# A change to a kernel

A Trainium2 kernel in raw Bass. Each change is traced through the code before it is run; then its result is given, and at the end why.

## The inputs

The reference program's inputs, by name, type and shape:

~~~text
L0_attn_x: float32 [8, 512, 256]
L0_attn_Wq: float32 [256, 1024]
L0_attn_Wk: float32 [256, 1024]
L0_attn_Wv: float32 [256, 1024]
L0_attn_W_pre_th: float32 [16, 16]
L0_attn_W_post_th: float32 [16, 16]
L0_attn_mem_k: float32 [16, 4, 64]
L0_attn_mem_v: float32 [16, 4, 64]
L0_attn_head_scale_params: float32 [1, 16, 1, 1]
L0_attn_Wg: float32 [256, 1024]
L0_attn_bg: float32 [1024]
L0_attn_Wo: float32 [1024, 256]
L0_ffn_cn_w1: float32 [256, 256]
L0_ffn_cn_b1: float32 [256]
L0_ffn_cn_w2: float32 [256, 128]
L0_ffn_cn_b2: float32 [128]
L0_ffn_cn_w3: float32 [128, 64]
L0_ffn_cn_b3: float32 [64]
L0_ffn_cn_w4: float32 [64, 1]
L0_ffn_cn_b4: float32 [1]
L0_ffn_gc_w1: float32 [256, 128]
L0_ffn_gc_b1: float32 [128]
L0_ffn_gc_w2: float32 [128, 64]
L0_ffn_gc_b2: float32 [64]
L0_ffn_gc_w3: float32 [64, 1]
L0_ffn_gc_b3: float32 [1]
L0_ffn_adaptive_range: float32 [1]
~~~

## The kernel

This version passes the check below. Parts that the changes do not touch are left out, as marked.

~~~python
import concourse.bass as bass
from concourse import mybir
import math
from contextlib import ExitStack
F32 = mybir.dt.float32
ALU = mybir.AluOpType
ACT = mybir.ActivationFunctionType
AX = mybir.AxisListType
B, N, D = 8, 512, 256
H, DH, MEM, TOPK = 16, 64, 4, 64
CYCLES = 3
P = 128
TPB = N // P
TILES = B * TPB
IG = 8
GPT = P // IG
GPB = N // IG
PAIRS = H // 2
# ... lines 19 to 35 stand in the diff
REDO_LAG = 4
FMAX = float(3.4028234663852886e38)
LN_EPS = 1e-5
QK_SCALE = 10.0
I32 = mybir.dt.int32
WINDOW = 16
TARGET = TOPK - 0.5
DAMP = 0.775
MASKED = -FMAX / 2
FIRST_TOP = TOPK // IG - 1
def normal_quantile(p):
    lo, hi = -9.0, 9.0
    for _ in range(60):
        mid = (lo + hi) / 2
        lo, hi = (mid, hi) if 0.5 * (1 + math.erf(mid / math.sqrt(2))) < p else (lo, mid)
    return lo
def aim(g):
# ... lines 53 to 60 left out
def ffn_phase(nc, tag, X, W, x_dram, out_dram, setup=None, ahead=(), reload=()):
    with ExitStack() as c:
        def sb(name, shape):
            return c.enter_context(nc.sbuf_tensor(f"{tag}_{name}", shape, F32))
        def sem(name):
            return c.enter_context(nc.semaphore(f"{tag}_{name}"))
# ... lines 67 to 107 left out
        NU = CYCLES * B
# ... lines 109 to 111 left out
        uses = [("x", 0), ("x", 1)]
        for k in range(STEPS):
            if k < NU:
                uses.append(("w1", k))
            if k + 2 < B:
                uses.append(("x", k + 2))
            if 0 <= k - (NU - 2) < B:
                uses.append(("back", k - (NU - 2)))
        uses += [("back", b) for b in range(STEPS - NU + 2, B)]
        place = {u: i for i, u in enumerate(uses)}
        def wide(*u):
            return wide_bank[place[u] % 2]
        def wide_free(pe, *u):
# ... lines 125 to 127 left out
            what, j = uses[i]
# ... lines 129 to 341 left out
        def _(act):
# ... lines 343 to 347 left out
            def context(h, piece):
                cols = slice(QUAD * h, QUAD * h + QUAD)
                dst, rows, w_bias, scale, func = ((g1, P, W.gc_b1, 1.0 / N, ACT.Gelu), (g2, 64, W.gc_b2, 1.0, ACT.Gelu),
                                                  (gth, P, W.gc_b3h, 0.5, ACT.Tanh))[piece]
                act.wait_ge(g_mm, 3 * h + piece + 1)
                nc.scalar.activation(dst[0:rows, cols], bank2[0:rows, 0:QUAD], func, bias=w_bias[0:rows, 0:1],
                                     scale=scale).then_inc(g_act, 1)
# ... lines 355 to 362 left out
            for k in range(STEPS):
# ... lines 364 to 367 left out
                if k < NU:
# ... lines 369 to 371 left out
                    for m in range(2):
                        act.wait_ge(w1_done, 2 * u + m + 1)
                        nc.scalar.activation(h1[u % 2][:, m, :], wide("w1", u)[:, m, :], ACT.Gelu,
                                             bias=W.cn_b1[:, m:m + 1]).then_inc(h1_ready, 1)
                if 0 <= k - 1 < NU:
# ... lines 377 to 380 left out
                    nc.scalar.activation(h2[u % 4][:, :], bank2[:, :], ACT.Gelu, bias=W.cn_b2[:, 0:1]).then_inc(h2_ready, 1)
                if 0 <= k - 2 < NU and k % 2:
# ... lines 383 to 386 left out
                    nc.scalar.activation(h3[pair % 2][:, :], bank3[:, :], ACT.Gelu, bias=W.cn_b3[:, 0:1]).then_inc(h3_ready, 1)
                if 0 <= k - 3 < NU and k % 2 == 0:
# ... lines 389 to 392 left out
                    nc.scalar.activation(tf[pair % 2][:, :, :], pair_out[:, :, :], ACT.Tanh, bias=W.cn_b4h[:, 0:1],
                                         scale=0.5).then_inc(tf_ready, 1)
# ... lines 395 to 400 left out
def place_weights(nc, ctx, W):
    def sb(name, shape):
        return ctx.enter_context(nc.sbuf_tensor(name, shape, F32))
    W.wide = {}
    W.cn_w3 = sb("cn_w3", [P, 64])
    W.cn_w4r = sb("cn_w4r", [P, P])
    W.cn_b1 = sb("cn_b1", [P, 2])
    W.cn_b2 = sb("cn_b2", [P, 1])
    W.cn_b3 = sb("cn_b3", [P, 1])
    W.cn_b4h = sb("cn_b4h", [P, 1])
    W.gc_w2 = sb("gc_w2", [P, 64])
    W.gc_w3r = sb("gc_w3r", [64, P])
    W.gc_b1 = sb("gc_b1", [P, 1])
    W.gc_b2 = sb("gc_b2", [64, 1])
    W.gc_b3h = sb("gc_b3h", [P, 1])
    W.sgn_ar07 = sb("sgn_ar07", [P, 1])
    W.sgn_ar03 = sb("sgn_ar03", [P, 1])
    W.sgn01 = sb("sgn01", [P, 1])
    W.ident = sb("ident", [P, P])
    W.neghalf = sb("neghalf", [P, 32])
    W.Wo = sb("Wo", [P, PAIRS, D])
    W.bgh = sb("bgh", [P, PAIRS])
    W.mixpre = sb("mixpre", [P, HALF])
    W.mixpost = sb("mixpost", [P, P])
    W.diagmask = sb("diagmask", [P, IG])
    W.half = sb("half", [P, 1])
    W.aim_first = sb("aim_first", [P, GPB])
    W.aim_slope = sb("aim_slope", [P, GPB])
    W.aim_base = sb("aim_base", [P, GPB])
    W.iotaM = sb("iotaM", [P, WINDOW])
    W.middle = sb("middle", [P, GPB])
    W.ones = sb("ones", [P, P])
    W.memkT = sb("memkT", [P, H, MEM])
def place_wide_weights(nc, ctx, W, tag, a):
    for name, shape in (("cn_w1", [P, 2, 256]), ("cn_w2", [P, 2, P]), ("gc_w1", [P, 2, P])):
        W.wide[name] = ctx.enter_context(nc.sbuf_tensor(f"{tag}_{name}", shape, F32))
    W.cn_w1, W.cn_w2, W.gc_w1 = (W.wide[n] for n in ("cn_w1", "cn_w2", "gc_w1"))
    return [(W.wide[n][:, :, :], a[n].rearrange("(k p) n -> p k n", p=P)) for n in ("cn_w1", "cn_w2", "gc_w1")]
class Setup:
    def __init__(self, nc, c, W, a, x1_dram):
        def tmp(name, shape):
            return c.enter_context(nc.sbuf_tensor(name, shape, F32))
        def sem(name):
            return c.enter_context(nc.semaphore(name))
        self.nc, self.W, self.x, self.x1_dram = nc, W, a["x"], x1_dram
# ... lines 446 to 507 left out
        for r in range(P // IG):
            rows = slice(IG * r, IG * r + IG)
            heads = r // QUARTER % 2 * IG
            self.second.append((self.wpre[rows, :], bcast(a["W_pre_th"], [[1, IG], [H, H]], heads)))
            self.second.append((self.wpost[rows, :], bcast(a["W_post_th"], [[1, IG], [H, H]], heads)))
            self.second.append((self.wrow[rows, :], bcast(a["W_pre_th"], [[H, IG], [1, H]], heads * H)))
# ... lines 514 to 527 left out
        nc, W = self.nc, self.W
# ... lines 529 to 541 left out
        nc, W = self.nc, self.W
# ... lines 543 to 558 left out
        nc, W, arc, sgn = self.nc, self.W, self.arc, self.sgn
# ... lines 560 to 572 left out
    def build_attention(self, dve):
        nc, W = self.nc, self.W
# ... lines 575 to 589 left out
        link(ts(W.bgh[:, :], self.bgc[:, :], 0.5, None, ALU.mult))
# ... lines 591 to 626 left out
def attention_phase(nc, W, token_weights, a, x_dram, out_dram, again):
    with ExitStack() as c:
        def sb(name, shape, dtype=F32):
            return c.enter_context(nc.sbuf_tensor(name, shape, dtype))
        def sem(name):
            return c.enter_context(nc.semaphore(name))
        Wq, Wk, Wv, Wg = token_weights
# ... lines 634 to 637 left out
        gate = [sb(f"gate{i}", [P, PAIRS, P]) for i in range(GBUFS)]
# ... lines 639 to 647 left out
        SC = sb("SC", [P, IG, J])
        raw = [sb(f"raw{i}", [P, 2, J]) for i in range(RAWS)]
        S = [sb(f"S{i}", [P, J]) for i in range(SBUFS)]
# ... lines 651 to 673 left out
        PT = [sb(f"PT{i}", [P, TPB, H, HALF]) for i in range(2)]
        PTtail = sb("PTtail", [MEM, H, IG])
        def bank(name):
            return c.enter_context(nc.psum_tensor(name, [P, 512], F32))
        bankD = c.enter_context(nc.psum_tensor("bankD", [P, 2, 512], F32))
# ... lines 679 to 686 left out
        raw_in = [sem(f"raw_in{i}") for i in range(RAWS)]
# ... lines 688 to 722 left out
        NT, NG, NU = TILES, TILES * GPT, 2 * TILES
        def half_width(u):
            return (u % (2 * TPB)) * HALF + HALF + MEM
# ... lines 726 to 729 left out
        def score_steps(u, q):
            w = half_width(u)
            cuts = [(0, w)] if w <= 512 else [(0, w // 2), (w // 2, w)]
            return [("s", u, q, lo, hi) for lo, hi in cuts]
        def score_all(u):
            return [s for q in range(4) for s in score_steps(u, q)]
        def two(what, j):
            return [(what, j, 0), (what, j, 1)]
        def values_at(t, g):
            if g == V1_AT and t % TPB == 1:
                return ("v", t)
            if g == 14 and t % TPB in ((1, 2) if V1_AT else (0, 1, 2)):
                return ("v", t + 1)
            if g == 14 and t == NT - 1:
                return ("w", t)
            return None
        def early_values(t, g):
            return t % TPB == 0 and g == V0_AT
        def slot(j):
            return j % (TPB + 1)
        def gates_turn(t):
            return GATES_AT[t % TPB]
        uses = [("xT", 0, 0)] + two("q", 0) + two("k", 0) + two("qT", 0) + two("kT", 0) + score_all(0)
        for t in range(NT):
            ahead = t + 1 < NT
            for g in range(0, GPT, 2):
# ... lines 756 to 780 stand in the diff
        assert len(place) == len(uses)
        before, last_use = {}, [0, 0]
        for i, u in enumerate(uses):
            banks = (0, 1) if u[0] == "s" else (u[2],)
            before[u] = max(last_use[d] for d in banks)
            for d in banks:
                last_use[d] = i + 1
        def pe_use(pe, u, emit):
            if before[u]:
                pe.wait_ge(D_read, before[u])
            emit().then_inc(D_full, 1)
        def act_use(act, u, emit):
            act.wait_ge(D_full, place[u] + 1)
            emit().then_inc(D_read, 1)
        def wait_read(eng, *u):
            eng.wait_ge(D_read, max(place[x] for x in u) + 1)
# ... lines 797 to 799 left out
            if n < 0:
                return 0
            return n // GPB * (GPB - FIRST_TOP) + max(n % GPB + 1 - FIRST_TOP, 0)
        def ranked_in(n0):
            return [n for n in (n0, n0 + 1) if 0 <= n < NG and is_ranked(n)]
        def ring(ns):
            return slice(ns[0] % RING, ns[-1] % RING + 1)
        def col(n):
            return slice(n % RING, n % RING + 1)
        def in_batch(ns):
            return slice(ns[0] % GPB, ns[-1] % GPB + 1)
        def parity(n):
            return n // GPB % 2
        def group(n):
            return slice(n % GPB, n % GPB + 1)
        @block.sync
# ... lines 816 to 821 stand in the diff
                pair, r = divmod(n, 2)
# ... lines 823 to 831 stand in the diff
                    sp.dma_start(out_dram[t * P:(t + 1) * P, :], xt[t % XBUFS][:, :]).then_inc(x_out, 16)
                if t >= 0 and n % GPT == 6 and t + XBUFS < NT:
                    sp.wait_ge(x_out, 16 * (t + 1))
                    sp.dma_start(xt[t % XBUFS][:, :], x_dram[(t + XBUFS) * P:(t + XBUFS + 1) * P, :]) \
                        .then_inc(x_in[t % XBUFS], 16)
            for t in range(NT - 3, NT):
                sp.wait_ge(x_added, t + 1)
                sp.dma_start(out_dram[t * P:(t + 1) * P, :], xt[t % XBUFS][:, :]).then_inc(x_out, 16)
            sp.wait_ge(x_out, 16 * NT)
        @block.tensor
        def _(pe):
            def xT(j):
                def emit():
                    for k in range(2):
                        last = nc.tensor.transpose(bankD[:, 0, k * P:(k + 1) * P], xn[:, k * P:(k + 1) * P], W.ident[:, :])
                    return last
                pe.wait_ge(xn_ready, j + 1)
                pe_use(pe, ("xT", j, 0), emit)
            def tokens(j, what, w, cols=slice(MEM, MEM + P), rows=P):
                wait_read(pe, ("xT", j, 0))
                if what in "vw":
                    pe.wait_ge(halo, j + 1)
                x = xnT[j % 2]
                for half in range(2):
                    def emit():
                        for k in range(2):
                            last = nc.tensor.matmul(bankD[0:rows, half, :], x[:, k, cols],
# ... lines 859 to 875 stand in the diff
                    def emit():
                        for q in range(4):
                            lo = (4 * half + q) * P
                            last = nc.tensor.transpose(bankD[:, half, q * P:(q + 1) * P], qk[:, i, lo:lo + P],
                                                       W.ident[:, :])
                        return last
                    pe_use(pe, (what, j, half), emit)
            def score(u, q):
                t, hh = divmod(u, 2)
                wait_read(pe, ("kT", t, 1))
                if u == 0:
                    pe.wait_ge(kmem, 2)
                for s in score_steps(u, q):
                    lo, hi = s[3:]
                    def emit():
                        for side_ in range(2):
                            for r in range(2):
                                rows, cols, pair = slice(64 * r, 64 * r + 64), slice(64 * side_, 64 * side_ + 64), 4 * side_ + q
                                last = nc.tensor.matmul(bankD[cols, r, 0:hi - lo],
                                                        QT[rows, pair, HALF * hh:HALF * hh + HALF], KT[rows, pair, lo:hi],
                                                        start=True, stop=True, skip_group_check=True)
                        return last
# ... lines 898 to 904 stand in the diff
                    if n0 // GPT >= 2:
                        pe.wait_ge(x_added, n0 // GPT - 1)
                    for part in range(2):
                        cols = slice(HALF * part, HALF * part + HALF)
                        nc.tensor.matmul(bankT[cols, P:P + MEM], W.mixpre[HALF:P, :], raw[pair % RAWS][HALF:P, part, 512:J],
                                         start=True, stop=True, skip_group_check=True)
                for part in range(2):
                    cols = slice(HALF * part, HALF * part + HALF)
                    for r in range(2):
                        rows, w = slice(HALF * r, HALF * r + HALF), wide(n0 + r)
                        last = nc.tensor.matmul(bankB[r][cols, 0:w], W.mixpre[rows, :], raw[pair % RAWS][rows, part, 0:w],
                                                start=True, stop=True, skip_group_check=True)
                last.then_inc(mixed, 1)
            def turn(n):
                t, g = divmod(n, GPT)
                pe.wait_ge(R_ready, n + 1)
# ... lines 921 to 933 left out
            def attend(u, pairs):
                t, hh = divmod(u, 2)
                if pairs[0] == 0:
# ... lines 937 to 940 left out
                    if hh:
                        wait_read(pe, ("w", t, 1) if t == NT - 1 else ("v", t + 1, 1))
# ... lines 943 to 945 left out
                for pair in pairs:
                    for jb in range(blocks):
                        for lo in range(2):
                            h = 2 * pair + lo
                            last = nc.tensor.matmul(bankM[64 * lo:64 * lo + 64, pair * HALF:(pair + 1) * HALF],
                                                    V[:, slot(t - blocks + 1 + jb), h * DH:(h + 1) * DH], PT[u % 2][:, jb, h, :],
                                                    start=jb == 0, stop=jb == blocks - 1, skip_group_check=True)
                    if hh:
                        for lo in range(2):
                            h = 2 * pair + lo
                            last = nc.tensor.matmul(
                                bankM[64 * lo:64 * lo + 64, (pair + 1) * HALF - IG:(pair + 1) * HALF],
# ... lines 958 to 961 left out
            def project(t):
# ... lines 963 to 967 left out
                for q in range(PAIRS):
                    last = nc.tensor.matmul(bankT[:, D:2 * D], gate[t % GBUFS][:, q, :], W.Wo[:, q, :], start=q == 0,
# ... lines 970 to 972 left out
            tokens(0, "q", Wq)
            tokens(0, "k", Wk)
            turn_qk(0, 0, "qT")
            turn_qk(0, 1, "kT")
            for q in range(4):
                score(0, q)
            for n0 in range(0, NG + LAG, 2):
                t, g = divmod(n0, GPT)
                live, ahead = n0 < NG, t + 1 < NT
                if live:
                    mix_pair(n0)
                    if g == 0 and ahead:
                        xT(t + 1)
                    if g == 2:
                        score(2 * t + 1, 0)
                    if g == 4:
# ... lines 989 to 1002 stand in the diff
                    turn(n0 + 1 - LAG)
                if live:
                    if g == 0 and ahead:
# ... lines 1006 to 1021 stand in the diff
                            tokens(j, "v", Wv, slice(0, P))
                        else:
                            tokens(j, "w", Wv, slice(P, P + MEM), MEM)
                if g == PROJECT_AT and 2 <= t < NT:
                    project(t - 2)
                if t and g % 8 < 6:
                    attend(2 * t - 2 + g // 8, ((0, 1, 2), (3, 4, 5), (6, 7))[g % 8 // 2])
            attend(NU - 1, range(PAIRS))
            project(NT - 2)
            project(NT - 1)
            pe.wait_ge(flagged, B)
            nc.tensor.matmul(bankB[0][:, 0:B], W.ones[:, :], flag[:, :], start=True, stop=True).then_inc(flag_sum, 1)
        @block.scalar
        def _(act):
            def xT(j):
                if j >= 2:
                    wait_read(act, ("g", j - 2, 1))
                act_use(act, ("xT", j, 0), lambda: nc.scalar.copy(
                    xnT[j % 2][:, :, MEM:MEM + P], bankD[:, 0, 0:D].rearrange("p (k n) -> p k n", k=2)))
            def project_qk(j, i, what):
# ... lines 1042 to 1045 left out
                for half in range(2):
                    cols = slice(half * 512, half * 512 + 512)
                    act.wait_ge(D_full, place[what, j, half] + 1)
                    ins = nc.scalar.activation(qksq[:, cols], bankD[:, half, :], ACT.Square)
                    if half:
                        ins.then_inc(sq_done, 1)
                    act_use(act, (what, j, half), lambda: nc.scalar.copy(qk[:, i, cols], bankD[:, half, :]))
            def values(j, what, rows=P):
                at = slot(j + (what == "w"))
                if j > TPB:
                    act.wait_ge(attended, 2 * ((j - TPB - 1) // TPB * TPB + TPB))
                for half in range(2):
                    act_use(act, (what, j, half), lambda: nc.scalar.copy(
                        V[0:rows, at, half * 512:half * 512 + 512], bankD[0:rows, half, :]))
            def memory_values(j):
                wait_read(act, ("v", j, 1))
                if j:
                    act.wait_ge(attended, 2 * j)
# ... lines 1064 to 1080 stand in the diff
                        QT[:, 4 * half:4 * half + 4, :].rearrange("p q (u i g) -> p (q u) i g", u=2, i=QUARTER),
                        bankD[:, half, :].rearrange("p (q g i) -> p q i g", q=8, i=QUARTER)))
            def kT(j):
                t = j % TPB
                for half in range(2):
                    act_use(act, ("kT", j, half), lambda: nc.scalar.copy(
                        KT[:, 4 * half:4 * half + 4, MEM + t * P:MEM + (t + 1) * P],
                        bankD[:, half, :].rearrange("p (q n) -> p q n", q=4)))
# ... lines 1089 to 1095 stand in the diff
            def evict(n):
                act.wait_ge(mixed, n // 2 + 1)
                if n >= SBUFS:
                    act.wait_ge(E_ready, n - SBUFS + 1)
                src = bankB[n % 2][:, 0:wide(n)]
                if is_ranked(n):
                    if is_wide(n):
                        nc.scalar.activation(S[n % SBUFS][:, 512:J], bankT[:, P:P + MEM], ACT.Identity,
                                             bias=W.aim_first[:, group(n)])
                    nc.scalar.activation(S[n % SBUFS][:, 0:wide(n)], src, ACT.Identity,
                                         bias=W.aim_first[:, group(n)]).then_inc(S_out, 1)
                else:
                    nc.scalar.copy(S[n % SBUFS][:, 0:wide(n)], src).then_inc(S_out, 1)
            def count_below(n):
                act.wait_ge(S_out, n + 1)
                if ranked_upto(n - 2):
                    act.wait_ge(below_done, ranked_upto(n - 2))
                w = group_width(n) - IG
                nc.scalar.activation(junk_first[n % 2][:, 0:w], S[n % SBUFS][:, 0:w], ACT.Sign, scale=-1.0,
                                     accum_out=below[:, col(n)]).then_inc(below_done, 1)
            def count_sides(n):
# ... lines 1117 to 1120 left out
                nc.scalar.activation(junk_side[n % 2][:, 0:w], S[n % SBUFS][:, 0:w], ACT.Sign,
                                     accum_out=signs[:, col(n)]).then_inc(signs_done, 1)
            def exp(n):
# ... lines 1124 to 1127 left out
                nc.scalar.activation(E[n % EBUFS][:, 0:w], S[n % SBUFS][:, 0:w], ACT.Exp, bias=nmax[:, col(n)]) \
# ... lines 1129 to 1144 left out
            project_qk(0, 0, "q")
            project_qk(0, 1, "k")
            qT(0)
            kT(0)
            for q in range(4):
                score(0, q)
            for n0 in range(0, NG + LAG, 2):
                t, g = divmod(n0, GPT)
                live, ahead = n0 < NG, t + 1 < NT
                if live:
                    evict(n0)
                    evict(n0 + 1)
                    if g == 0 and ahead:
                        xT(t + 1)
                    if g == 2:
                        score(2 * t + 1, 0)
                    if g == 4:
# ... lines 1162 to 1175 stand in the diff
                    count_sides(n)
                for n in (n0 - 2, n0 - 1):
                    if 0 <= n < NG:
                        exp(n)
                if n0 >= LAG:
                    out_PT(n0 - LAG)
                    out_PT(n0 + 1 - LAG)
                if live:
                    if g == 0 and ahead:
# ... lines 1185 to 1200 stand in the diff
                    if g == 14 and t % TPB == 0:
                        memory_values(t)
            act.wait_ge(mem_in, 16 * B)
        @block.gpsimd
        def _(pool):
            def ln_rstd(j):
                pool.wait_ge(xn_stats, j + 1)
                nc.gpsimd.tensor_tensor(rstd[:, :], mv[:, 1:2], W.neghalf[:, 0:1], ALU.pow).then_inc(xn_rstd, 1)
            def copy_halo(j):
                dst = xnT[j % 2][:, :, 0:MEM]
                if j >= 2:
                    wait_read(pool, ("v", j - 2, 1))
                if j == 0:
                    nc.gpsimd.memset(dst, 0.0).then_inc(halo, 1)
                else:
                    wait_read(pool, ("xT", j - 1, 0))
                    nc.gpsimd.tensor_copy(dst, xnT[1 - j % 2][:, :, P:P + MEM]).then_inc(halo, 1)
# ... lines 1218 to 1225 left out
            def mask(n):
                w = group_width(n)
                pool.wait_ge(S_out, n + 1)
                nc.gpsimd.tensor_tensor(S[n % SBUFS][:, w - IG:w], S[n % SBUFS][:, w - IG:w], W.diagmask[:, :],
# ... lines 1230 to 1249 left out
            for n0 in range(0, NG + LAG, 2):
                t, g = divmod(n0, GPT)
                live, ahead = n0 < NG, t + 1 < NT
# ... lines 1253 to 1277 left out
                if live and g == 8 and t + 2 < NT:
                    ln_rstd(t + 2)
        @block.vector
        def _(dve):
# ... lines 1282 to 1307 left out
            def gate_half(u):
                t, hh = divmod(u, 2)
                cols = slice(HALF * hh, HALF * hh + HALF)
                dve.wait_ge(attended, u + 1)
                wait_read(dve, ("g", t, 1))
                gated_ = gate[t % GBUFS][:, :, cols]
# ... lines 1314 to 1320 left out
            def row_max(n):
# ... lines 1322 to 1324 left out
                row = S[n % SBUFS][:, 0:group_width(n)]
# ... lines 1326 to 1331 left out
            def select_pair(n0):
# ... lines 1333 to 1335 left out
                if ranked:
# ... lines 1337 to 1348 left out
                    for n in ranked:
                        w = group_width(n)
                        at[n] = step(nc.vector.tensor_scalar(
                            near[n % 2][:, 0:w].bitcast(I32), S[n % SBUFS][:, 0:w].bitcast(I32), flip[:, col(n)], None,
# ... lines 1353 to 1376 left out
                for n in both:
# ... lines 1378 to 1385 left out
                    at[n] = step(nc.vector.scalar_tensor_tensor(
                        out=E[n % EBUFS][:, 0:w], in0=S[n % SBUFS][:, 0:w], scalar=least, in1=E[n % EBUFS][:, 0:w],
# ... lines 1388 to 1396 left out
                dve.wait_ge(flagged, i + 1)
            mk = W.memkT[:, :, :].rearrange("p (q a) m -> p q a m", a=2)
            nc.vector.tensor_copy(KT[0:64, :, 0:MEM], mk[0:64, :, 0, :]).then_inc(kmem, 1)
            nc.vector.tensor_copy(KT[64:128, :, 0:MEM], mk[64:128, :, 1, :]).then_inc(kmem, 1)
            ln_stats(0)
            ln_apply(0)
            squares(0, 0)
            squares(0, 1)
            ln_stats(1)
            ln_apply(1)
            for n in range(4):
                row_max(n)
            squares(1, 0)
            squares(1, 1)
            for n0 in range(0, NG, 2):
                t, g = divmod(n0, GPT)
# ... lines 1413 to 1419 stand in the diff
                    ln_apply(t + 2)
                if g % 8 == 2 and t:
                    gate_half(2 * t - 2 + g // 8)
                if g == 14 and t + 2 < NT:
                    squares(t + 2, 0)
                if g == 6 and t >= 2:
                    residual(t - 2)
                if g == 2 and t and t + 1 < NT:
                    squares(t + 1, 1)
                if (n0 + 2) % GPB == 0:
                    mark_batch(n0 // GPB)
            gate_half(NU - 2)
            gate_half(NU - 1)
            residual(NT - 2)
            residual(NT - 1)
            dve.wait_ge(flag_sum, 1)
            nc.vector.tensor_scalar(again[:, :], bankB[0][:, 0:B], P - 0.5, None, ALU.is_lt).then_inc(tk, 1)
def redo_phase(nc, W, token_weights, a, x_dram, out_dram, again):
    with ExitStack() as c:
        def sb(name, shape):
            return c.enter_context(nc.sbuf_tensor(f"redo_{name}", shape, F32))
        Wq, Wk, Wv, Wg = token_weights
# ... lines 1442 to 1445 left out
        gate = [sb(f"gate{i}", [P, PAIRS, P]) for i in range(2)]
# ... lines 1447 to 1455 left out
        raw = [sb(f"raw{i}", [P, J]) for i in range(2)]
# ... lines 1457 to 1467 left out
        def bank(name):
            return c.enter_context(nc.psum_tensor(f"redo_{name}", [P, 512], F32))
# ... lines 1470 to 1472 left out
        bankD = [bank(f"bankD{i}") for i in range(2)]
# ... lines 1474 to 1486 left out
        def body(mode, b):
            first = mode == "first"
            with ExitStack() as cs:
# ... lines 1490 to 1526 left out
                NT = 1 if first else TPB
                NG = NT * GPT
                D_uses = []
                for T in range(NT):
# ... lines 1531 to 1550 left out
                def pe_use(pe, j, step, emit):
                    i, k = D_index(j, step)
                    d = D_bank(j, step)
                    if k:
                        pe.wait_ge(D_read[d], k)
                    emit(bankD[d]).then_inc(D_full, 1)
                def act_use(act, j, step, emit, also=None):
                    i, k = D_index(j, step)
                    d = D_bank(j, step)
                    act.wait_ge(D_full, i + 1)
                    if also:
                        also(bankD[d])
                    emit(bankD[d]).then_inc(D_read[d], 1)
# ... lines 1564 to 1616 left out
                def pe_xT(pe, j):
# ... lines 1618 to 1620 left out
                    def emit(d):
                        for k in range(2):
                            last = nc.tensor.transpose(d[:, k * P:(k + 1) * P], xn[:, k * P:(k + 1) * P], W.ident[:, :])
                        return last
                    pe_use(pe, j, "xT", emit)
                def pe_tokens(pe, j, what, w, cols=slice(MEM, MEM + P), rows=P):
# ... lines 1627 to 1631 left out
                    for half in range(2):
                        def emit(d):
                            for k in range(2):
                                last = nc.tensor.matmul(d[0:rows, :], x[:, k, cols], w[:, k, half * 512:half * 512 + 512],
                                                        start=k == 0, stop=k == 1)
                            return last
                        pe_use(pe, j, f"{what}{half}", emit)
                def pe_gates(pe, j):
                    x = xnT[tpar(j)]
                    for half in range(2):
                        def emit(d):
                            for q in range(4):
                                for k in range(2):
                                    col = (4 * half + q) * P
                                    last = nc.tensor.matmul(d[:, q * P:(q + 1) * P], Wg[:, k, col:col + P],
                                                            x[:, k, MEM:MEM + P], start=k == 0, stop=k == 1)
                            return last
                        pe_use(pe, j, f"g{half}", emit)
                def pe_turn(pe, j, i, what):
                    pe.wait_ge(qk_ready, 2 * full(j) + i + 1)
                    for half in range(2):
                        def emit(d):
                            for q in range(4):
                                col = (2 * q + half) * P
                                last = nc.tensor.transpose(d[:, q * P:(q + 1) * P], qk[:, i, col:col + P], W.ident[:, :])
                            return last
                        pe_use(pe, j, f"{what}{half}", emit)
                def act_xT(act, j):
                    if full(j):
                        act.wait_ge(D_full, D_index(j - 1, "g1")[0] + 1)
                    act_use(act, j, "xT", lambda d: nc.scalar.copy(
                        xnT[tpar(j)][:, :, MEM:MEM + P], d[:, 0:D].rearrange("p (k n) -> p k n", k=2)))
                def act_qk(act, j, i, what):
# ... lines 1665 to 1668 left out
                    for half in range(2):
# ... lines 1670 to 1674 left out
                        act_use(act, j, f"{what}{half}",
                                lambda d: nc.scalar.copy(qk[:, i, cols], d[:, :]), square)
                def act_v(act, j, what, rows=P):
                    t = j % TPB + (what == "w")
                    for half in range(2):
                        cols = slice(half * 512, half * 512 + 512)
                        dst = V[0:rows, t, cols]
                        act_use(act, j, f"{what}{half}",
                                lambda d: nc.scalar.copy(dst, d[0:rows, :]))
                def act_gates(act, j):
                    for half in range(2):
                        def emit(d):
                            for q in range(4):
                                pair = 4 * half + q
                                last = nc.scalar.activation(gate[tpar(j)][:, pair, :], d[:, q * P:(q + 1) * P],
                                                            ACT.Tanh, bias=W.bgh[:, pair:pair + 1], scale=0.5)
                            return last
                        act_use(act, j, f"g{half}", emit)
                def act_qT(act, j):
                    if not first:
                        act.wait_ge(scored, j * GPT)
                    for half in range(2):
                        def emit(d):
                            for lo in range(2):
                                rows = slice(64 * lo, 64 * lo + 64)
                                slot = (2 * half + lo) * IG
                                dst = Q[rows, :, half::2, slot:slot + IG].rearrange("p g q i -> p q g i")
                                last = nc.scalar.copy(dst, d[rows, :].rearrange("p (q g i) -> p q g i", q=4, i=IG))
                            return last
                        act_use(act, j, f"qT{half}", emit)
                def act_kT(act, j):
                    t = j % TPB
                    dst = KT[:, :, MEM + t * P:MEM + (t + 1) * P]
                    for half in range(2):
                        act_use(act, j, f"kT{half}", lambda d: nc.scalar.copy(
# ... lines 1710 to 1779 left out
                def pe_mix(pe, n):
# ... lines 1781 to 1783 left out
                    last = nc.tensor.matmul(bankB[n % 2][:, 0:wide(n)], mixpre[:, :], raw[n % 2][:, 0:wide(n)],
                                            start=True, stop=True)
                    if is_wide(n):
                        last = nc.tensor.matmul(bankM[:, MEM:2 * MEM], mixpre[:, :], raw[n % 2][:, 512:J],
# ... lines 1788 to 1808 left out
                def pe_attend(pe, t):
# ... lines 1810 to 1817 left out
                    if t + 1 < NT:
                        wait_read(pe, t + 1, "kT0")
                    blocks = [(jb, P) for jb in range(t % TPB + 1)] + [(t % TPB + 1, MEM)]
                    for pair in range(PAIRS):
                        dst = bankM if pair < 4 else bankD[0]
                        for i, (jb, rows) in enumerate(blocks):
                            for lo in range(2):
                                h = 2 * pair + lo
                                last = nc.tensor.matmul(dst[64 * lo:64 * lo + 64, (pair % 4) * P:(pair % 4 + 1) * P],
# ... lines 1827 to 1837 left out
                def _(pe):
                    pe_scores(pe, 0)
                    for n0 in range(0, NG + REDO_LAG, 2):
                        t, g = divmod(n0, GPT)
                        ahead = t + 1 < NT
# ... lines 1843 to 1878 left out
                    pe_project(pe, NT - 1)
                def act_raw(act, n):
# ... lines 1881 to 1883 left out
                    last = nc.scalar.copy(raw[n % 2][:, 0:wide(n)], bankA[:, 0:wide(n)])
                    if is_wide(n):
                        last = nc.scalar.copy(raw[n % 2][:, 512:J], bankM[:, 0:MEM])
# ... lines 1887 to 1895 left out
                def act_exp(act, n):
# ... lines 1897 to 1900 left out
                    nc.scalar.activation(E[n % 4][:, 0:w], S[n % REDO_SBUFS][:, 0:w], ACT.Exp,
                                         bias=nmax[:, n % 8:n % 8 + 1]).then_inc(exp_done, 1)
# ... lines 1903 to 1916 left out
                def _(act):
                    act_raw(act, 0)
                    for n0 in range(0, NG + REDO_LAG, 2):
                        t, g = divmod(n0, GPT)
                        ahead = t + 1 < NT
# ... lines 1922 to 1956 left out
                def _(pool):
                    for n0 in range(0, NG + REDO_LAG, 2):
# ... lines 1959 to 1977 left out
                        ahead = t + 1 < NT
# ... lines 1979 to 2001 left out
                def _(sp):
# ... lines 2003 to 2006 left out
                    for t in range(NT):
# ... lines 2008 to 2011 left out
                        if t + TPB < NT:
                            sp.wait_ge(x_out, 16 * (t + 1))
                            sp.dma_start(xt[t % TPB][:, :], rows(x_dram, t + TPB)).then_inc(x_in[t % TPB], 16)
                    sp.wait_ge(x_out, 16 * NT)
                @block.vector
                def _(dve):
                    def gate_tile(t):
# ... lines 2019 to 2021 left out
                        for half, src in enumerate((bankM, bankD[0])):
                            q = slice(4 * half, 4 * half + 4)
                            last = nc.vector.scalar_tensor_tensor(
                                out=oT[:, q, :], in0=gate[t % 2][:, q, :], scalar=1.0,
# ... lines 2026 to 2077 left out
                    for n0 in range(0, NG, 2):
                        t, g = divmod(n0, GPT)
                        ahead = t + 1 < NT
# ... lines 2081 to 2094 left out
                    gate_tile(NT - 1)
                    residual(NT - 1)
# ... lines 2097 to 2160 left out
def build(nc, a, out):
# ... lines 2162 to 2164 left out
    with ExitStack() as ctx:
        W = Weights()
        place_weights(nc, ctx, W)
        names = ("Wq", "Wk", "Wv", "Wg")
        token_weights = [ctx.enter_context(nc.sbuf_tensor(n, [P, 2, HD], F32)) for n in names]
# ... lines 2170 to 2179 left out
NAMES = {'x': 'L0_attn_x', 'Wq': 'L0_attn_Wq', 'Wk': 'L0_attn_Wk', 'Wv': 'L0_attn_Wv', 'Wg': 'L0_attn_Wg',
# ... lines 2181 to 2203 left out
~~~

## The check

Each version is built for the chip and then run in the instruction-level simulator with its race detector on. The run must end, and the outputs must be finite and agree with the reference within bounds. A version can fail by a data race, a semaphore race, a deadlock, NaN or inf, wrong values, a read of memory that it has not written, or a refusal by the build. The simulator fills memory that was never written with NaN and refuses most reads of bytes that still belong to an earlier tile.

## Change 1, to the kernel above

~~~diff
--- before.py
+++ after.py
@@ -19,17 +19,17 @@
 HD = H * DH
 J = N + MEM
 HALF = P // 2
-SBUFS = 8
+SBUFS = 6
 EBUFS = 6
 RBUFS = 4
 XBUFS = 6
 GBUFS = 3
-PROJECT_AT = 8
-GATES_AT = (6, 6, 6, 6)
-V0_AT = 4
+PROJECT_AT = 6
+GATES_AT = (12, 10, 10, 10)
+V0_AT = 2
 V1_AT = 2
 LAG = 6
-RAWS = 3
+RAWS = 4
 QUARTER = IG // 2
 RING = 16
 REDO_SBUFS = 6
@@ -756,25 +756,23 @@
                 if g == 0 and ahead:
                     uses += [("xT", t + 1, 0)] + two("q", t + 1)
                 if g == 2:
-                    uses += score_steps(2 * t + 1, 0) + score_steps(2 * t + 1, 1)
-                if g == 4:
-                    uses += score_steps(2 * t + 1, 2)
+                    uses += score_steps(2 * t + 1, 0)
                 if early_values(t, g):
                     uses += two("v", t)
+                if g == 2:
+                    uses += score_steps(2 * t + 1, 1)
+                if g == 4:
+                    uses += score_steps(2 * t + 1, 2) + score_steps(2 * t + 1, 3)
                 if g == 4 and ahead:
                     uses += two("k", t + 1)
-                if g == 6:
-                    uses += score_steps(2 * t + 1, 3)
                 if g == 8 and ahead:
                     uses += two("qT", t + 1) + two("kT", t + 1)
                 if g == 10 and ahead:
-                    uses += score_steps(2 * t + 2, 0)
+                    uses += score_steps(2 * t + 2, 0) + score_steps(2 * t + 2, 1)
                 if g == 12 and ahead:
-                    uses += score_steps(2 * t + 2, 1) + score_steps(2 * t + 2, 2)
-                if g == 14 and ahead:
-                    uses += score_steps(2 * t + 2, 3)
-                if g == gates_turn(t):
-                    uses += two("g", t)
+                    uses += score_steps(2 * t + 2, 2) + score_steps(2 * t + 2, 3)
+                if g - gates_turn(t) in (0, 2):
+                    uses.append(("g", t, (g - gates_turn(t)) // 2))
                 if values_at(t, g):
                     uses += two(*values_at(t, g))
         place = {u: i for i, u in enumerate(uses)}
@@ -816,6 +814,7 @@
         def _(sp):
             for t in range(XBUFS):
                 sp.dma_start(xt[t][:, :], x_dram[t * P:(t + 1) * P, :]).then_inc(x_in[t], 16)
+            rows_of_SC = SC[:, :, :].rearrange("(a s) i w -> a s i w", s=2 * IG)
             for n in range(NG):
                 u, g = divmod(n, IG)
                 wait_read(sp, score_all(u)[-1])
@@ -823,9 +822,9 @@
                 if pair >= RAWS:
                     sp.wait_ge(mixed, pair - RAWS + 1)
                 w = group_width(n)
-                for part in range(2):
-                    sp.dma_start(raw[pair % RAWS][HALF * r:HALF * r + HALF, part, 0:w],
-                                 SC[2 * g + part:P:2 * IG, :, 0:w]).then_inc(raw_in[pair % RAWS], 16)
+                sp.dma_start(raw[pair % RAWS][HALF * r:HALF * r + HALF, :, 0:w],
+                             rows_of_SC[:, 2 * g:2 * g + 2, :, 0:w].rearrange("a s i w -> a i s w")) \
+                    .then_inc(raw_in[pair % RAWS], 16)
                 t = n // GPT - 3
                 if t >= 0 and n % GPT == 2:
                     sp.wait_ge(x_added, t + 1)
@@ -859,17 +858,16 @@
                                                     w[:, k, half * 512:half * 512 + 512], start=k == 0, stop=k == 1)
                         return last
                     pe_use(pe, (what, j, half), emit)
-            def gates(j):
+            def gates(j, half):
                 x = xnT[j % 2]
-                for half in range(2):
-                    def emit():
-                        for q in range(4):
-                            for k in range(2):
-                                lo = (4 * half + q) * P
-                                last = nc.tensor.matmul(bankD[:, half, q * P:(q + 1) * P], Wg[:, k, lo:lo + P],
-                                                        x[:, k, MEM:MEM + P], start=k == 0, stop=k == 1)
-                        return last
-                    pe_use(pe, ("g", j, half), emit)
+                def emit():
+                    for q in range(4):
+                        for k in range(2):
+                            lo = (4 * half + q) * P
+                            last = nc.tensor.matmul(bankD[:, half, q * P:(q + 1) * P], Wg[:, k, lo:lo + P],
+                                                    x[:, k, MEM:MEM + P], start=k == 0, stop=k == 1)
+                    return last
+                pe_use(pe, ("g", j, half), emit)
             def turn_qk(j, i, what):
                 pe.wait_ge(qk_ready, 2 * j + i + 1)
                 for half in range(2):
@@ -898,7 +896,7 @@
                     pe_use(pe, s, emit)
             def mix_pair(n0):
                 pair = n0 // 2
-                pe.wait_ge(raw_in[pair % RAWS], 64 * (pair // RAWS + 1))
+                pe.wait_ge(raw_in[pair % RAWS], 32 * (pair // RAWS + 1))
                 if n0:
                     pe.wait_ge(S_out, n0)
                 if is_wide(n0 + 1):
@@ -989,14 +987,12 @@
                         score(2 * t + 1, 2)
                     if early_values(t, g):
                         tokens(t, "v", Wv, slice(0, P))
-                    if g == 6:
-                        score(2 * t + 1, 3)
                     if g == 8 and ahead:
                         turn_qk(t + 1, 0, "qT")
+                    if g == 10 and ahead:
+                        score(2 * t + 2, 0)
                     if g == 12 and ahead:
-                        score(2 * t + 2, 1)
-                    if g == 14 and ahead:
-                        score(2 * t + 2, 3)
+                        score(2 * t + 2, 2)
                 if n0 >= LAG:
                     turn(n0 - LAG)
                 if n0 >= LAG:
@@ -1006,16 +1002,18 @@
                         tokens(t + 1, "q", Wq)
                     if g == 2:
                         score(2 * t + 1, 1)
+                    if g == 4:
+                        score(2 * t + 1, 3)
                     if g == 4 and ahead:
                         tokens(t + 1, "k", Wk)
                     if g == 8 and ahead:
                         turn_qk(t + 1, 1, "kT")
                     if g == 10 and ahead:
-                        score(2 * t + 2, 0)
+                        score(2 * t + 2, 1)
                     if g == 12 and ahead:
-                        score(2 * t + 2, 2)
-                    if g == gates_turn(t):
-                        gates(t)
+                        score(2 * t + 2, 3)
+                    if g - gates_turn(t) in (0, 2):
+                        gates(t, (g - gates_turn(t)) // 2)
                     if values_at(t, g):
                         what, j = values_at(t, g)
                         if what == "v":
@@ -1064,17 +1062,16 @@
                 with nc.allow_non_contiguous_dma("64 columns a head"):
                     act.dma_start(V[0:MEM, slot(j), :].rearrange("m (h d) -> m h d", d=DH),
                                   a["mem_v"].rearrange("h m d -> m h d")).then_inc(mem_in, 16)
-            def gates(j):
-                if j >= GBUFS:
+            def gates(j, half):
+                if j >= GBUFS and half == 0:
                     act.wait_ge(projected, j - GBUFS + 1)
-                for half in range(2):
-                    def emit():
-                        for q in range(4):
-                            pair = 4 * half + q
-                            last = nc.scalar.activation(gate[j % GBUFS][:, pair, :], bankD[:, half, q * P:(q + 1) * P],
-                                                        ACT.Tanh, bias=W.bgh[:, pair:pair + 1], scale=0.5)
-                        return last
-                    act_use(act, ("g", j, half), emit)
+                def emit():
+                    for q in range(4):
+                        pair = 4 * half + q
+                        last = nc.scalar.activation(gate[j % GBUFS][:, pair, :], bankD[:, half, q * P:(q + 1) * P],
+                                                    ACT.Tanh, bias=W.bgh[:, pair:pair + 1], scale=0.5)
+                    return last
+                act_use(act, ("g", j, half), emit)
             def qT(j):
                 for half in range(2):
                     act_use(act, ("qT", j, half), lambda: nc.scalar.copy(
@@ -1089,7 +1086,7 @@
             def score(u, q):
                 if q == 0 and u:
                     for pair in range(IG // 2 * u - RAWS, IG // 2 * u):
-                        act.wait_ge(raw_in[pair % RAWS], 64 * (pair // RAWS + 1))
+                        act.wait_ge(raw_in[pair % RAWS], 32 * (pair // RAWS + 1))
                 for s in score_steps(u, q):
                     lo, hi = s[3:]
                     act_use(act, s, lambda: nc.scalar.copy(SC[:, 2 * q:2 * q + 2, lo:hi], bankD[:, :, 0:hi - lo]))
@@ -1162,14 +1159,12 @@
                         score(2 * t + 1, 2)
                     if early_values(t, g):
                         values(t, "v")
-                    if g == 6:
-                        score(2 * t + 1, 3)
                     if g == 8 and ahead:
                         qT(t + 1)
+                    if g == 10 and ahead:
+                        score(2 * t + 2, 0)
                     if g == 12 and ahead:
-                        score(2 * t + 2, 1)
-                    if g == 14 and ahead:
-                        score(2 * t + 2, 3)
+                        score(2 * t + 2, 2)
                 for n in ranked_in(n0):
                     count_below(n)
                 for n in ranked_in(n0 - 2):
@@ -1185,16 +1180,18 @@
                         project_qk(t + 1, 0, "q")
                     if g == 2:
                         score(2 * t + 1, 1)
+                    if g == 4:
+                        score(2 * t + 1, 3)
                     if g == 4 and ahead:
                         project_qk(t + 1, 1, "k")
                     if g == 8 and ahead:
                         kT(t + 1)
                     if g == 10 and ahead:
-                        score(2 * t + 2, 0)
+                        score(2 * t + 2, 1)
                     if g == 12 and ahead:
-                        score(2 * t + 2, 2)
-                    if g == gates_turn(t):
-                        gates(t)
+                        score(2 * t + 2, 3)
+                    if g - gates_turn(t) in (0, 2):
+                        gates(t, (g - gates_turn(t)) // 2)
                     if values_at(t, g):
                         what, j = values_at(t, g)
                         values(j, what, P if what == "v" else MEM)
@@ -1413,7 +1410,7 @@
                 if 2 <= n0 and n0 + 2 < NG:
                     row_max(n0 + 2)
                     row_max(n0 + 3)
-                if g == 2 and t + 2 < NT:
+                if g == 0 and t + 2 < NT:
                     ln_stats(t + 2)
                 select_pair(n0)
                 if g == 6 and t + 2 < NT:
~~~

### Trace

1. Hunks, in order.
- Constants: `SBUFS` 8→6, `RAWS` 3→4, `PROJECT_AT` 8→6, `GATES_AT` (12,10,10,10), `V0_AT` 2.
- `uses`: scores move earlier, gate halves sit two groups apart.
- sync: one DMA per group from `rows_of_SC` replaces two.
- tensor: `gates(j, half)`; the `raw_in` threshold becomes 32; score calls move.
- scalar: the same moves, and the `projected` wait only at half 0.
- vector: `ln_stats(t + 2)` moves from g 2 to g 0.

2. Space. Two `S` buffers go: 2·516·4 = 4128 bytes a partition. One `raw` of [P, 2, 516] comes: 4128 bytes. The net is zero.

3. Does the engine order equal `uses`? `D_full` and `D_read` only count, so any mismatch breaks the protocol.
- g 0: xT, q, unchanged.
- g 2: `uses` has score 0, v when t%4==0, score 1, v when t%4==1. Tensor and scalar emit score 0 and early v before the turns, then score 1, then `values_at`. Equal.
- g 4: score 2, score 3, k. Score 2 is in the first block, then score 3 and k. Equal.
- g 8: qT, kT.
- g 10: score 0, score 1, then g half 0 for t%4≠0. Equal.
- g 12: score 2, score 3, then g half 1, or half 0 for t%4==0. Equal.
- g 14: g half 1 for t%4==0, then v or w.
- Tile 31 has t%4==3, so its gates fall at 10 and 12 without scores, then w at 14. Each key enters once, so `assert len(place) == len(uses)` holds.

4. Can a gate half lose its bank to the scores between the halves? `before[u]` takes the last use of each bank. Half 1 therefore waits for the read of the score before it, and each score waits for both banks.

5. Semaphore counts on `raw_in`. A pair has groups r=0 and r=1, one DMA each, hence 2·16 = 32. Pair 0 waits 32; pair 4 reuses slot 0 and waits 64. Pair 4 is issued after `mixed` ≥ 1, and mix 0 had itself waited for 32. The Trainium skill's DMA page says only the full count proves landing; two transfers share the semaphore, but the wait is for both in full and the next use is behind `mixed`. Closed.

6. Is `SC` free before it is overwritten? For u=1, `range(4u - 4, 4u)` gives pairs 0..3, exactly all pairs of unit 0. For u=2t+2 it gives 8t+4..8t+7. Pair 8t+7 needs `mixed` ≥ 8t+4, met by the mix at g 6, before the score at g 10. For u=2t+1, pair 8t+3 needs `mixed` ≥ 8t, met in the preceding tile. No cycle.

7. `SBUFS` = 6. `evict(n)` waits `E_ready` ≥ n-5. Vector at n0 runs `row_max(n0 + 3)`, needing evict(n0+3), which needs `E_ready` ≥ n0-2, that is groups up to n0-3. `select_pair(n0 - 4)` finishes those. `select_pair(n0)` needs exp(n0), which the scalar queue reaches in iteration n0+2 after evict(n0+3): the same bound. Start: evict(6) waits for 1, group 0; the initial `row_max(0..3)` needs none. Vector at g 2 blocks in `gate_half(2t-2)` until attend at tensor g 4; that needs evict up to 16t+5, `E_ready` ≥ 16t, already given by groups to 16t-1. At g 14, `squares(t+2, 0)` needs q from scalar iteration 16t+16, whose evict(16t+17) asks for `E_ready` ≥ 16t+12; `select_pair(16t+14)` has passed.

8. `PROJECT_AT` = 6. Project(t-2) needs gate_half(2t-3), at vector g 10 of t-1: earlier. `residual(t - 2)` at g 6 meets it. The wide `bankT` mix waits `x_added` ≥ t-1; the width 64·8+4 = 516 puts it at g 14 of t%4==3, after the project. The helper `is_wide` is left out. The earlier scalar read of `bankT[:, P:P + MEM]` is closed by `pe.wait_ge(S_out, n0)` at g 6.

9. Gates late. `xT(j)` on scalar waits ("g", j-2, 1); for xT(t+1) at g 0 of t this is at most g 14 of t-1. `gate_half` for tile t runs in tile t+1 and waits ("g", t, 1). Gate buffer reuse: j waits `projected` ≥ j-2, finished by g 6 of t-1; half 1 follows half 0 on the same queue. Closed.

10. Early v at g 2. It waits `halo` ≥ t+1. The pool loop placement is left out, but v for t%4==1 already stood at g 2. The `V` slot: v(9) waits `attended` ≥ 16, reached in tile 8. `memory_values` at g 14 still follows v.

11. K and Q tiles: `qT(t+1)` at g 8 overwrites `QT` after scores of 2t+1, now all at g 4 or before on the tensor queue, where matmuls complete in order. Safe.

12. `ln_stats(t+2)` at g 0 follows `ln_apply(t+1)` at g 6 of t-1, which had needed the rstd read of `mv`. x tile t+2 is loaded by sync at n=16(t-1)+6, after residual(t-4), done in tile t-2. The body is left out; no cycle appears.

13. The new DMA. Source: `"(a s) i w -> a s i w"` with s=16, slice 2g:2g+2, then `a i s w`: [8, 8, 2, w]. Destination [64, 2, w]. Flat order sends SC[16a+2g+s, i] to partition 64r+8a+i, part s, exactly the old two transfers. Bounds for g=7: s = 14, 15, partition 127 at most. Element counts match: 128·w.

14. Is it legal? The third source dimension steps one whole partition. The Trainium skill's DMA page says such an SBUF-side pattern builds and runs but mis-addresses on the chip: the step stays in dim 0's partition row. Then s=1 would read 4128 elements beyond, past the end of `SC`. The same skill's SBUF page says flat partition·row+element indexing reads that step as a move to another partition. So nothing refuses the build, and the result hangs on which reading the simulator takes; the printed lines do not show it. Under the flat one the values are right; under the chip's, part 1 of `raw` is foreign bytes from the first group on.

15. Weighing. Order, counts, buffers and space close. The riskiest access is `rows_of_SC[:, 2 * g:2 * g + 2, :, 0:w]`; its order is guarded by `wait_read(sp, score_all(u)[-1])` and the 32-count waits, and its flat addresses equal the old ones. The forecast is a pass in the simulator, with a substantial reservation: physical addressing would bring wrong or foreign data.

Verdict before the run: it passes the check (chance of passing: 60 in 100).

### Result

The version was refused by the build.

~~~text
AssertionError: Cannot rearrange SBTensorHandle or PSumTensorHandle across different partitions
  line 2198, in kernel: build(nc, aps, out)
  line 2173, in build: attention_phase(nc, W, token_weights, a, x1_dram, x2_dram, again)
  line 813, in attention_phase: @block.sync
  line 817, in _: rows_of_SC = SC[:, :, :].rearrange("(a s) i w -> a s i w", s=2 * IG)
~~~

## Trying a fix

The message names `rows_of_SC = SC[:, :, :].rearrange("(a s) i w -> a s i w", s=2 * IG)` and says that an on-chip tensor cannot be rearranged across partitions. With `IG` = 8, the 128 partitions of `SC` are cut into 8 rows `a` of 16 partitions `s`, so `s` becomes a second partition dimension, and the build refuses the view before any DMA is made. The line came with the one-DMA form. A group needs partitions 16a + 2g and 16a + 2g + 1; their steps alternate between 1 and 15, so no single leading dimension names them. The Trainium skill's page "DMA: Bandwidth & Descriptors" asks for separate DMAs. The repair supplies one transfer per `part`, four per pair, and puts both `raw_in` waits back to 4·16 = 64; the rest of the change stays.

~~~diff
--- before.py
+++ after.py
@@ -815,5 +815,4 @@
             for t in range(XBUFS):
                 sp.dma_start(xt[t][:, :], x_dram[t * P:(t + 1) * P, :]).then_inc(x_in[t], 16)
-            rows_of_SC = SC[:, :, :].rearrange("(a s) i w -> a s i w", s=2 * IG)
             for n in range(NG):
                 u, g = divmod(n, IG)
@@ -823,7 +822,7 @@
                     sp.wait_ge(mixed, pair - RAWS + 1)
                 w = group_width(n)
-                sp.dma_start(raw[pair % RAWS][HALF * r:HALF * r + HALF, :, 0:w],
-                             rows_of_SC[:, 2 * g:2 * g + 2, :, 0:w].rearrange("a s i w -> a i s w")) \
-                    .then_inc(raw_in[pair % RAWS], 16)
+                for part in range(2):
+                    sp.dma_start(raw[pair % RAWS][HALF * r:HALF * r + HALF, part, 0:w],
+                                 SC[2 * g + part:P:2 * IG, :, 0:w]).then_inc(raw_in[pair % RAWS], 16)
                 t = n // GPT - 3
                 if t >= 0 and n % GPT == 2:
@@ -897,5 +896,5 @@
             def mix_pair(n0):
                 pair = n0 // 2
-                pe.wait_ge(raw_in[pair % RAWS], 32 * (pair // RAWS + 1))
+                pe.wait_ge(raw_in[pair % RAWS], 64 * (pair // RAWS + 1))
                 if n0:
                     pe.wait_ge(S_out, n0)
@@ -1087,5 +1086,5 @@
                 if q == 0 and u:
                     for pair in range(IG // 2 * u - RAWS, IG // 2 * u):
-                        act.wait_ge(raw_in[pair % RAWS], 32 * (pair // RAWS + 1))
+                        act.wait_ge(raw_in[pair % RAWS], 64 * (pair // RAWS + 1))
                 for s in score_steps(u, q):
                     lo, hi = s[3:]
~~~

Each source now steps 16 partitions in dim 0 alone, as in the passing kernel. Both waits count all four transfers of a pair, and pair + 4 is issued only behind `mixed`, so a slot's next increments follow the counted ones. The two `S` buffers given up pay for the fourth `raw`. What remains is what the refusal hid: `SBUFS` = 6, `PROJECT_AT` = 6, the moved scores, late gates, early `v` and the moved `ln_stats`, with left-out waits. Their printed orders close, so a pass is likely. Chance of passing: 79 in 100.

The patched version passed the check.

The run confirms that one slice per `part` builds and that four transfers with waits of 64 pass together with the schedule changes; no hunk was tested alone, and the patched version was not run on a chip. The patch cures the fault for the check and gives up the single DMA per group. The cause's "before any DMA is made" is false: the loop over `XBUFS` calls `sp.dma_start` six times before that line.

## Why change 1 failed

The rule that decides the case comes from the builder: `rearrange` on an `SBTensorHandle` or `PSumTensorHandle` may not go across different partitions, and splitting the partition axis into `a` and `s` does. The flat addresses of the result play no part in that.

The former lines never asked for such a view. They sliced `SC[2 * g + part:P:2 * IG, :, 0:w]`, which keeps one partition dimension with one step. The pattern in `place_wide_weights` that does split a leading axis acts on the weight inputs `a[n]`, not on an on-chip tensor.

On a chip. The build refuses this version, so no program exists and nothing reaches a chip.

The trace in hindsight. Step 14 went wrong. It had the right line and the right property, a whole-partition step outside dim 0, and then concluded "So nothing refuses the build". It took the remark that such a pattern builds and runs as covering every way of making one, and never asked whether `rearrange` accepts a split of `SC`'s first axis.

The code gave a warning: the printed on-chip rearranges, such as `"p (k n) -> p k n"`, leave the partition letter alone. It does not print the assertion itself.

Step 15 rested the forecast on how the simulator would address the view, a question that no run reached. Step 13's mapping is right as flat arithmetic only. The recounts in steps 2, 6 and 7 hold. Step 5's 32 fitted the single DMA, and 64 fits the two in the patched version. The scheduling changes that the trace closed remain in the patched version and passed there together, which supports those closures.

To carry over. When a change merges DMAs by a `rearrange` of an SBUF tensor, check first whether the pattern goes across partitions, as a split of the leading axis into several rows of partitions does. On an `SBTensorHandle` or `PSumTensorHandle`, as here, the builder refuses that view however correct its flat addresses look.
